# A change to a kernel

A Trainium2 kernel in raw Bass. Each change is traced through the code before it is run; then its result is given, and at the end why.

## The inputs

From the reference program:

~~~python
kernel_name = 'mk_audio_tower_d1_tok_audfeat256_r4_fec024'
~~~

The reference program's inputs, by name, type and shape:

~~~text
x: float32 [64, 125, 16]
L0_tok_W: float32 [64, 256]
L0_tok_b: float32 [64]
L0_tok_gamma: float32 [64]
L0_tok_beta: float32 [64]
L0_attn_Wq: float32 [64, 512]
L0_attn_Wk: float32 [64, 512]
L0_attn_Wv: float32 [64, 512]
L0_attn_Wo: float32 [512, 64]
L0_ffn_gate_w: float32 [64, 16]
L0_ffn_gate_b: float32 [16]
L0_ffn_w1: float32 [16, 64, 128]
L0_ffn_b1: float32 [16, 128]
L0_ffn_w2: float32 [16, 128, 64]
L0_ffn_b2: float32 [16, 64]
L0_ffn_gamma: float32 [64]
L0_ffn_beta: float32 [64]
~~~

## The kernel

This version passes the check below. Parts that the changes do not touch are left out, as marked.

~~~python
from contextlib import ExitStack
import concourse.bass as bass
from concourse import mybir
B, S, FEAT = 64, 125, 16
PATCH, STRIDE = 16, 8
P = (S - PATCH) // STRIDE + 1
D, H, E, F = 64, 8, 16, 128
C = STRIDE * FEAT
Q = P + PATCH // STRIDE - 1
TOK = B * P
T = 112
NT = TOK // T
BT = T // P
HALVES = 2
TH = NT // HALVES
N = TH * T
QUADS = 4
W = T // QUADS
PAD = 32
HP = H // 2
# ... lines 21 to 27 stand in the diff
    ctx = ExitStack()
    with ctx:
        def sb(name, shape, dt=F32):
            return ctx.enter_context(nc.sbuf_tensor(name, shape, dt))
        def sem(name):
# ... lines 33 to 45 stand in the diff
        w1_raw = sb("w1_raw", [128, E, F])
        w2_sb = sb("w2_sb", [128, E, D])
        sel_raw = sb("sel_raw", [2 * E, EP * 128 + 128 + N])
        sel = sb("sel", [2 * E, EP * 128], F32R)
        apart_j, apart_i = sb("apart_j", [2, 128], F32R), sb("apart_i", [2, N], F32R)
        fold = sb("fold", [128, 2, D], F32R)
        a_hi, a_lo = sb("a_hi", [128, HP, 2, D], F32R), sb("a_lo", [128, HP, 2, D], F32R)
        b_hi, b_lo = sb("b_hi", [128, HP, 2, D], F32R), sb("b_lo", [128, HP, 2, D], F32R)
        gw_hi, gw_lo = sb("gw_hi", [128, E], F32R), sb("gw_lo", [128, E], F32R)
# ... lines 55 to 68 stand in the diff
        stack2 = sb("stack2", [T, NT, 2, D], F32R)
        stats = sb("stats", [T, 4, NT, 6])
        mv = sb("mv", [T, 4, NT, 2])
        var = sb("var", [T, 4, NT])
        rstd = sb("rstd", [T, 4, NT])
        mhalf = sb("mhalf", [T, NT])
        xs = sb("xs", [128, NT * QUADS, PAD], F32R)
# ... lines 76 to 78 left out
        att = sb("att", [128, HALVES, TH // 2, 4 * HP, W])
        bd = sb("bd", [128, HALVES, TH // 2, 4 * HP, QUADS, W])
        oT = sb("oT", [128, HALVES, TH // 2 * T])
# ... lines 82 to 87 left out
        at8 = sb("at8", [T, HALVES, TH, 8], mybir.dt.uint32)
        gap = sb("gap", [T, HALVES, 3, TH])
        gs = sb("gs", [T, HALVES, TH, 2 * E], F32R)
        gT = sb("gT", [2 * E, TOK], F32R)
        h1e = sb("h1e", [128, 2, 2, N])
        gbc = sb("gbc", [128, 2, N])
        xT_flat = xT[:, :, :, :].rearrange("c h k n -> c (h k n)")
# ... lines 95 to 132 stand in the diff
            ov = out.rearrange("b p d -> (b p) d").rearrange("(t p) d -> p t d", p=T)
            for h in range(HALVES):
                sp.wait_ge(dve_out, h + 1)
                sp.dma_start(ov[:, h * TH:(h + 1) * TH, :], half(res, h)).then_inc(stored, 16)
# ... lines 137 to 142 stand in the diff
            def inverse_root(n, h):
                pool.wait_ge(dve_var, NORMS.index((n, h)) + 1)
                nc.gpsimd.tensor_tensor(rstd[:, n, h * TH:(h + 1) * TH], var[:, n, h * TH:(h + 1) * TH],
                                        mhalf[:, h * TH:(h + 1) * TH], ALU.pow).then_inc(pool_rstd, 1)
            pool.wait_ge(pool_half, 1)
# ... lines 148 to 175 stand in the diff
                    inverse_root(3, 0)
            inverse_root(3, 1)
        @block.scalar
        def _(act):
            act.dma_start(first[:, :], first_in).then_inc(ld_first, 16)
# ... lines 181 to 211 stand in the diff
                    act.wait_ge(pe_t, HP * h + p + 1)
                    nc.scalar.copy(tT[:, p, h * N:(h + 1) * N], bank[T_BANK[h][p]][:, 0:N]).then_inc(act_t, 1)
            def move_u(h):
                for i in (0, 2):
                    act.wait_ge(pe_u, TH * h + i + 1)
                    nc.scalar.copy(u[:, h * TH + i, :], bank[U_BANK[h][i]][:, :]).then_inc(act_u, 1)
            def sigmoids(h):
                for par in range(2):
                    act.wait_ge(pe_s, 2 * h + par + 1)
                    nc.scalar.activation(att[:, h, :, par * 2 * HP:(par + 1) * 2 * HP, :],
                                         bank[S_BANK[h][par]][:, 0:N].rearrange("p (c a w) -> p c a w", a=2 * HP, w=W),
                                         ACT.Sigmoid, scale=float(D) ** 0.5).then_inc(act_sig, 1)
            def expand(h):
                act.wait_ge(act_sig, 2 * h + 2)
                if h == 0:
# ... lines 227 to 236 stand in the diff
            def move_xs2(h):
                act.wait_ge(pe_xs2, h + 1)
                nc.scalar.copy(xs2[:, h * N:(h + 1) * N], bank[(0, 7)[h]][:, 0:N]).then_inc(act_xs2, 1)
            def gate_weights(h):
# ... lines 241 to 258 stand in the diff
            def hidden(k):
                h, p = STEPS[k]
# ... lines 261 to 267 stand in the diff
                if k >= 2:
                    act.wait_ge(dve_part, k - 1)
                nc.scalar.copy(gbc[:, k % 2, :], bank[6][:, 0:N]).then_inc(act_g, 1)
# ... lines 271 to 277 stand in the diff
            move_gT(0)
            move_gates(0)
            high_part(stack2, xn2, dve_xn2, act_hi2, 1)
            hidden(2)
            move_gates(1)
            move_xs2(1)
            for k in range(3, len(STEPS)):
# ... lines 285 to 292 left out
        def _(dve):
            made = [0]
            def link(ins):
                made[0] += 1
                ins.then_inc(dve_link, 1)
                dve.wait_ge(dve_link, made[0])
            def bcast(row):
# ... lines 300 to 338 stand in the diff
                                        ALU.subtract).then_inc(signal, 1)
            def low(dst, src, high, ready, signal, h):
                dve.wait_ge(high, h + 1)
# ... lines 342 to 357 stand in the diff
                                      bank[4][:, :]).then_inc(dve_xff, 1)
            def move_t(h):
                for p in (1, 3):
                    dve.wait_ge(pe_t, HP * h + p + 1)
                    nc.vector.tensor_copy(tT[:, p, h * N:(h + 1) * N], bank[T_BANK[h][p]][:, 0:N]).then_inc(dve_t, 1)
            def move_u(h):
                for i in (1, 3):
                    dve.wait_ge(pe_u, TH * h + i + 1)
                    nc.vector.tensor_copy(u[:, h * TH + i, :], bank[U_BANK[h][i]][:, :]).then_inc(dve_u, 1)
            def expand(h):
# ... lines 368 to 383 stand in the diff
                dve.wait_ge(pe_lg, h + 1)
                nc.vector.tensor_tensor(lg[:, h, :, :], bank[(6, 7)[h]][0:T, 0:TH * E].rearrange(
                    "p (t e) -> p t e", e=E), bcast(gateb), ALU.add).then_inc(dve_lg, 1)
                dve.wait_ge(dve_lg, h + 1)
                for i in range(TH):
                    last = nc.vector.max(top8[:, h, i, :], lg[:, h, i, :])
                link(last)
                nc.vector.tensor_tensor(gap[:, h, 0, :], top8[:, h, :, 1], top8[:, h, :, 0],
                                        ALU.subtract).then_inc(dve_gap, 1)
                for i in range(TH):
                    last = nc.vector.max_index(at8[:, h, i, :], top8[:, h, i, :], lg[:, h, i, :])
                link(last)
            def spread_gates(h):
# ... lines 397 to 403 left out
                nc.vector.tensor_tensor(gs[:, h, :, E:2 * E], g[:, h, :, :], f32(gs[:, h, :, 0:E]),
                                        ALU.subtract).then_inc(dve_gate, 1)
            def gated(k):
                h, p = STEPS[k]
                dve.wait_ge(pe_o, k + 1)
                dve.wait_ge(act_g, k + 1)
                if p == 0:
                    dst = acc[:, h, :]
# ... lines 412 to 418 stand in the diff
                                               scalar=b12T[:, E + p:E + p + 1], in1=gbc[:, k % 2, :],
                                               op0=ALU.add, op1=ALU.mult).then_inc(dve_part, 1)
            def hidden(k):
                h, p = STEPS[k]
# ... lines 423 to 452 stand in the diff
            hidden(0)
            spread_gates(0)
            hidden(1)
            residual(1)
# ... lines 457 to 459 left out
            low(stack2, xn2, act_hi2, dve_xn2, dve_lo2, 1)
            gated(1)
            for k in range(3, len(STEPS)):
                hidden(k)
                gated(k - 1)
                if k == 4:
                    gates(1)
# ... lines 467 to 493 stand in the diff
                for p in range(HP):
                    last = mm(bank[bk][:, p * 128:(p + 1) * 128], w[:, 0, p, :], w[:, 1, p, :], start=True, stop=True)
                last.then_inc(signal, 1)
            embed(0)
# ... lines 498 to 507 stand in the diff
                mm(bank[4][:, :], fold[:, :, :], xs[:, h * TH * QUADS:(h + 1) * TH * QUADS, :],
                   start=True, stop=True).then_inc(pe_xff, 1)
            def queries(h, p, bk):
                rhs = xs[:, h * TH * QUADS:(h + 1) * TH * QUADS, 0:W]
                mm(bank[bk][:, 0:N], a_hi[:, p, :, :], rhs, start=True, stop=False)
                mm(bank[bk][:, 0:N], a_lo[:, p, :, :], rhs, start=False, stop=True).then_inc(pe_t, 1)
            def values(t, bk):
                lhs = xs[:, t * QUADS:(t + 1) * QUADS, :]
                mm(bank[bk][:, :], lhs, b_hi[:, :, :, :], start=True, stop=False)
                mm(bank[bk][:, :], lhs, b_lo[:, :, :, :], start=False, stop=True).then_inc(pe_u, 1)
            def scores(h, bk):
                for par in range(2):
                    r = slice(par * D, (par + 1) * D)
                    mm(bank[bk[par]][:, 0:N], apart_j[:, :], apart_i[:, :], start=True, stop=True)
                    for i, t in enumerate(tiles(h)):
                        for q in range(QUADS):
                            at = t * T + q * W
                            last = mm(bank[bk[par]][q * PAD:(q + 1) * PAD, i * HP * W:(i + 1) * HP * W],
                                      xff[r, t * QUADS + q, :], tT[r, :, at:at + W], start=False, stop=True,
# ... lines 527 to 550 stand in the diff
                    last = nc.tensor.transpose(bank[bk][:, i * T:(i + 1) * T], f32(stack2[:, t, :, :]),
                                               ident[0:T, 0:T])
                last.then_inc(pe_xs2, 1)
            def gate_logits(h, bk):
                pe.wait_ge(act_xs2, h + 1)
                for i, t in enumerate(tiles(h)):
                    for w, first in ((gw_hi, True), (gw_lo, False)):
# ... lines 558 to 605 stand in the diff
            def layer1(k):
                h, p = STEPS[k]
                if k >= 2:
# ... lines 609 to 615 stand in the diff
            def spread(k):
                h, p = STEPS[k]
                pe.wait_ge(act_gT, h + 1)
                if k:
                    pe.wait_ge(act_g, k)
                mm(bank[6][:, 0:N], sel[:, p * 128:(p + 1) * 128], gT[:, h * N:(h + 1) * N],
                   start=True, stop=True).then_inc(pe_g, 1)
            def layer2(k):
                h, p = STEPS[k]
                pe.wait_ge(act_z, k + 1)
                pe.wait_ge(dve_z, k + 1)
                if k >= 2:
                    pe.wait_ge(dve_part, k - 1)
                for i in range(2):
                    last = mm(bank[4 + k % 2][i * D:(i + 1) * D, 0:N], w2_sb[:, 2 * p + i, :], h1e[:, k % 2, i, :],
                              start=True, stop=True)
                last.then_inc(pe_o, 1)
            def gates_first(h, bk):
                pe.wait_ge(dve_gate, h + 1)
                for i in range(TH):
                    last = nc.tensor.transpose(bank[bk][0:2 * E, i * T:(i + 1) * T], f32(gs[:, h, i, :]),
# ... lines 637 to 649 stand in the diff
            layer1(0)
            tokens_first(1, 7)
            layer1(1)
            pe.wait_ge(ld_w2, 16)
            layer2(0)
            layer1(2)
            gates_first(0, 6)
            layer2(1)
# ... lines 658 to 664 stand in the diff
            gate_logits(1, 7)
            spread(2)
            for k in range(4, len(STEPS)):
# ... lines 668 to 681 stand in the diff
    import concourse.bacc as _bacc
    from concourse import mybir as _mybir
    from concourse.bass_utils import run_bass_kernel_spmd as _run
    v = {n.removeprefix("L0_"): _np.asarray(a) for n, a in inputs.items()}
    f4 = _np.float32
    def spread_rows(a, n=128):
        return _np.broadcast_to(a[None, :], (n, a.shape[0]))
    def by_pair(a):
        return a.reshape(-1, D, HP, 2).transpose(3, 1, 2, 0).reshape(128, HP, -1)
    rows = v["x"].reshape(B, S * FEAT)[:, :Q * C].reshape(B, Q, C)
# ... lines 692 to 702 stand in the diff
        for par in range(2):
            out[par, :, :, par, :] = a.reshape(2, D, HP, D)[par]
        return out.reshape(128, HP, 128)
    wo = v["attn_Wo"].reshape(D, HP, 2, D).transpose(2, 0, 1, 3).reshape(128, HP, D)
    qk_in = _np.stack([_np.tile(by_pair(v["attn_Wq"]), (1, 1, 2)), block_diagonal(by_pair(v["attn_Wk"]))], axis=1)
    vo_in = _np.stack([_np.tile(by_pair(v["attn_Wv"]), (1, 1, 2)), block_diagonal(wo)], axis=1)
    w1_in = _np.tile(v["ffn_w1"].transpose(1, 0, 2), (2, 1, 1))
# ... lines 710 to 727 left out
    res = _run(nc, [arrays], core_ids=[0])
    return res.results[0]["out_dram"]
~~~

## The check

Each version is built for the chip and then run in the instruction-level simulator with its race detector on. The run must end, and the outputs must be finite and agree with the reference within bounds. A version can fail by a data race, a semaphore race, a deadlock, NaN or inf, wrong values, a read of memory that it has not written, or a refusal by the build. The simulator fills memory that was never written with NaN and refuses most reads of bytes that still belong to an earlier tile.

## Change 1, to the kernel above

~~~diff
--- before.py
+++ after.py
@@ -21,7 +21,7 @@
 EP = E // 2
 EPS = 1e-5
 APART = -2.0 ** 100
-ROWS = 6 * D + 2 * E + E + EP
+ROWS = 5 * D + 2 * E + E + EP
 def audio_tower(nc, x_in, first_in, rows_in, qk_in, vo_in, w1_in, w2_in, gate_in, sel_in, out):
     F32, F32R = mybir.dt.float32, mybir.dt.float32r
     ALU, ACT, AX = mybir.AluOpType, mybir.ActivationFunctionType, mybir.AxisListType
@@ -33,13 +33,14 @@
             return ctx.enter_context(nc.semaphore(name))
         def f32(ap):
             return ap.bitcast(F32)
-        first = sb("first", [128, 2 * D + 128])
+        first = sb("first", [128, 2 * D + 128 + D])
         tokwT = first[:, 0:2 * D].rearrange("p (c d) -> p c d", d=D)
         ident = first[:, 2 * D:2 * D + 128]
+        tokb = first[0:1, 2 * D + 128:].unsqueeze(1).broadcast_to([1, TH, D])
         rows = sb("rows", [128, ROWS])
-        tokb, tokg, tokbe, ffng, ffnbe = (rows[0:T, i * D:(i + 1) * D] for i in range(5))
-        gateb, ids = rows[0:T, 5 * D:5 * D + E], rows[0:T, 5 * D + E:5 * D + 2 * E]
-        idup, b12T = rows[:, 5 * D + 2 * E:6 * D + 2 * E], rows[:, 6 * D + 2 * E:]
+        tokg, tokbe, ffng, ffnbe = (rows[0:T, i * D:(i + 1) * D] for i in range(4))
+        gateb, ids = rows[0:T, 4 * D:4 * D + E], rows[0:T, 4 * D + E:4 * D + 2 * E]
+        idup, b12T = rows[:, 4 * D + 2 * E:5 * D + 2 * E], rows[:, 5 * D + 2 * E:]
         qk_w = sb("qk_w", [128, 2, HP, 128])
         vo_w = sb("vo_w", [128, 2, HP, 128])
         gw_raw = sb("gw_raw", [128, E])
@@ -55,14 +56,12 @@
         w1_hi, w1_lo = sb("w1_hi", [128, E, F], F32R), sb("w1_lo", [128, E, F], F32R)
         xT = sb("xT", [128, HALVES, 2, N])
         warm = sb("warm", [128, 1])
-        idle = sb("idle", [128, 512], mybir.dt.bfloat16)
-        yb = sb("yb", [T, NT, D])
+        idle = sb("idle", [128, 128], mybir.dt.bfloat16)
+        ones = sb("ones", [1, T])
         h0 = sb("h0", [T, NT, D])
-        h1 = sb("h1", [T, NT, D])
         xn = sb("xn", [T, NT, D])
         dev = sb("dev", [T, NT, D])
         xn2 = sb("xn2", [T, NT, D])
-        y2 = sb("y2", [T, NT, D])
         h1b = sb("h1b", [T, NT, D])
         res = sb("res", [T, NT, D])
         stack = sb("stack", [T, NT, 2, D], F32R)
@@ -95,38 +94,42 @@
         part = xT_flat[:, 0:2 * N].rearrange("p (i n) -> p i n", n=N)
         acc = xT_flat[:, 2 * N:4 * N].rearrange("p (i n) -> p i n", n=N)
         bank = [ctx.enter_context(nc.psum_tensor(f"bank{i}", [128, 512], F32)) for i in range(8)]
-        ld_x = [sem(f"ld_x{i}") for i in range(HALVES)]
+        ld_x = [sem(f"ld_x{i}") for i in range(3)]
         ld_first, ld_rows, ld_qk, ld_vo, ld_gw, ld_w1, ld_w2, ld_sel = (
             sem(n) for n in ("ld_first", "ld_rows", "ld_qk", "ld_vo", "ld_gw", "ld_w1", "ld_w2", "ld_sel"))
         stored = sem("stored")
-        (pe_y, pe_a, pe_b, pe_xs, pe_xff, pe_t, pe_u, pe_s, pe_av, pe_oT, pe_xs2, pe_lg, pe_gT, pe_z, pe_g, pe_o,
+        (pe_y, pe_a, pe_b, pe_xs, pe_xff, pe_t, pe_u, pe_s, pe_av, pe_h1, pe_xs2, pe_lg, pe_gT, pe_z, pe_g, pe_o,
          pe_fin) = (sem(n) for n in (
-             "pe_y", "pe_a", "pe_b", "pe_xs", "pe_xff", "pe_t", "pe_u", "pe_s", "pe_av", "pe_oT", "pe_xs2", "pe_lg",
+             "pe_y", "pe_a", "pe_b", "pe_xs", "pe_xff", "pe_t", "pe_u", "pe_s", "pe_av", "pe_h1", "pe_xs2", "pe_lg",
              "pe_gT", "pe_z", "pe_g", "pe_o", "pe_fin"))
         (act_a, act_b, act_w1, act_hi, act_xs, act_t, act_u, act_sig, act_bd, act_oT, act_hi2, act_xs2, act_top,
          act_gT, act_z, act_g, act_sel, act_gw) = (sem(n) for n in (
              "act_a", "act_b", "act_w1", "act_hi", "act_xs", "act_t", "act_u", "act_sig", "act_bd", "act_oT",
              "act_hi2", "act_xs2", "act_top", "act_gT", "act_z", "act_g", "act_sel", "act_gw"))
-        (dve_link, dve_idle, dve_zero, dve_y, dve_var, dve_xn, dve_lo, dve_a, dve_b, dve_xff, dve_t, dve_u, dve_bd,
-         dve_h1, dve_xn2, dve_lo2, dve_lg, dve_gap, dve_gate, dve_z, dve_part, dve_out, dve_gw, dve_fold) = (
+        (dve_link, dve_ones, dve_zero, dve_y, dve_var, dve_xn, dve_lo, dve_a, dve_b, dve_xff, dve_t, dve_u, dve_bd,
+         dve_xn2, dve_lo2, dve_lg, dve_gap, dve_gate, dve_z, dve_part, dve_out, dve_gw, dve_fold,
+         dve_h0, dve_xs, dve_fin) = (
              sem(n) for n in (
-                 "dve_link", "dve_idle", "dve_zero", "dve_y", "dve_var", "dve_xn", "dve_lo", "dve_a", "dve_b",
-                 "dve_xff", "dve_t", "dve_u", "dve_bd", "dve_h1", "dve_xn2", "dve_lo2", "dve_lg", "dve_gap",
-                 "dve_gate", "dve_z", "dve_part", "dve_out", "dve_gw", "dve_fold"))
-        pool_pads, pool_bd, pool_half, pool_rstd, pool_w1, pool_acc, pool_h1b = (
-            sem(n) for n in ("pool_pads", "pool_bd", "pool_half", "pool_rstd", "pool_w1", "pool_acc", "pool_h1b"))
+                 "dve_link", "dve_ones", "dve_zero", "dve_y", "dve_var", "dve_xn", "dve_lo", "dve_a", "dve_b",
+                 "dve_xff", "dve_t", "dve_u", "dve_bd", "dve_xn2", "dve_lo2", "dve_lg", "dve_gap",
+                 "dve_gate", "dve_z", "dve_part", "dve_out", "dve_gw", "dve_fold", "dve_h0", "dve_xs", "dve_fin"))
+        pool_idle, pool_pads, pool_bd, pool_half, pool_rstd, pool_w1, pool_acc = (
+            sem(n) for n in ("pool_idle", "pool_pads", "pool_bd", "pool_half", "pool_rstd", "pool_w1", "pool_acc"))
         block = ctx.enter_context(nc.Block())
         def tiles(h):
             return range(h * TH, (h + 1) * TH)
         def half(ap, h):
             return ap[:, h * TH:(h + 1) * TH, :]
         NORMS = [(0, 0), (1, 0), (0, 1), (1, 1), (2, 0), (2, 1), (3, 0), (3, 1)]
+        SUMMED = (EP - 1, EP - 2)
         STEPS = [(h, p) for h in range(HALVES) for p in range(EP)]
         @block.sync
         def _(sp):
-            sp.dma_start(xT[:, 0, :, :], x_in[0]).then_inc(ld_x[0], 16)
+            for c in range(2):
+                cols = slice(c * N // 2, (c + 1) * N // 2)
+                sp.dma_start(xT[:, 0, :, cols], x_in[0][:, :, cols]).then_inc(ld_x[c], 16)
             sp.dma_start(qk_w[:, :, :, :], qk_in).then_inc(ld_qk, 16)
-            sp.dma_start(xT[:, 1, :, :], x_in[1]).then_inc(ld_x[1], 16)
+            sp.dma_start(xT[:, 1, :, :], x_in[1]).then_inc(ld_x[2], 16)
             sp.dma_start(vo_w[:, :, :, :], vo_in).then_inc(ld_vo, 16)
             sp.dma_start(w1_raw[:, :, :], w1_in).then_inc(ld_w1, 16)
             sp.dma_start(w2_sb[:, :, :], w2_in).then_inc(ld_w2, 16)
@@ -137,6 +140,7 @@
             sp.wait_ge(stored, 16 * HALVES)
         @block.gpsimd
         def _(pool):
+            nc.gpsimd.memset(idle[:, :].bitcast(mybir.dt.uint32), 0).then_inc(pool_idle, 1)
             nc.gpsimd.memset(mhalf[:, :], -0.5).then_inc(pool_half, 1)
             nc.gpsimd.memset(f32(xs[:, :, :]), 0.0).then_inc(pool_pads, 1)
             nc.gpsimd.memset(bd[:, 0, :, :, :, :], 0.0).then_inc(pool_bd, 1)
@@ -148,28 +152,23 @@
             w1_chunks = iter(range(8))
             def w1_low(n):
                 for _, c in zip(range(n), w1_chunks):
+                    pool.wait_ge(act_w1, c // 2 + 1)
                     r = slice(c * E // 8, (c + 1) * E // 8)
                     nc.gpsimd.tensor_tensor(w1_lo[:, r, :], w1_raw[:, r, :], f32(w1_hi[:, r, :]),
                                             ALU.subtract).then_inc(pool_w1, 1)
             inverse_root(0, 0)
             inverse_root(1, 0)
-            pool.wait_ge(act_w1, 1)
-            w1_low(1)
             inverse_root(0, 1)
             w1_low(1)
             inverse_root(1, 1)
-            w1_low(6)
+            w1_low(7)
             inverse_root(2, 0)
             inverse_root(2, 1)
-            for h in range(HALVES):
-                pool.wait_ge(dve_h1, h + 1)
-                nc.gpsimd.tensor_tensor(half(h1b, h), half(h1, h), ffnbe.unsqueeze(1).broadcast_to([T, TH, D]),
-                                        ALU.add).then_inc(pool_h1b, 1)
             for k, (h, p) in enumerate(STEPS):
-                if 0 < p < EP - 1:
+                if 0 < p < SUMMED[h]:
                     pool.wait_ge(dve_part, k + 1)
                     if p > 1:
-                        pool.wait_ge(pool_acc, h * (EP - 2) + p - 1)
+                        pool.wait_ge(pool_acc, h * (SUMMED[0] - 1) + p - 1)
                     nc.gpsimd.tensor_tensor(acc[:, h, :], acc[:, h, :], part[:, k % 2, :],
                                             ALU.add).then_inc(pool_acc, 1)
                 if h == 1 and p == 2:
@@ -181,31 +180,34 @@
             act.dma_start(rows[:, :], rows_in).then_inc(ld_rows, 16)
             act.dma_start(gw_raw[:, :], gate_in).then_inc(ld_gw, 16)
             act.dma_start(sel_raw[:, :], sel_in).then_inc(ld_sel, 16)
-            act.wait_ge(dve_idle, 1)
+            act.wait_ge(pool_idle, 1)
             nc.scalar.activation(warm[:, :], idle[:, 0:1], ACT.Sigmoid)
             def folded_high(dst, bk, ready, signal):
                 act.wait_ge(ready, 1)
                 nc.scalar.copy(dst[:, :, :, :], bank[bk][:, :]).then_inc(signal, 1)
-            folded_high(a_hi, 7, pe_a, act_a)
-            act.wait_ge(ld_w1, 16)
-            nc.scalar.copy(w1_hi[:, :, :], w1_raw[:, :, :]).then_inc(act_w1, 1)
-            folded_high(b_hi, 6, pe_b, act_b)
-            act.wait_ge(ld_gw, 16)
-            nc.scalar.copy(gw_hi[:, :], gw_raw[:, :]).then_inc(act_gw, 1)
+            def w1_high(c):
+                act.wait_ge(ld_w1, 16)
+                r = slice(c * E // 4, (c + 1) * E // 4)
+                nc.scalar.copy(w1_hi[:, r, :], w1_raw[:, r, :]).then_inc(act_w1, 1)
             def high_part(dst, src, ready, signal, h):
                 act.wait_ge(ready, h + 1)
                 nc.scalar.copy(dst[:, h * TH:(h + 1) * TH, 0, :], half(src, h)).then_inc(signal, 1)
-            high_part(stack, xn, dve_xn, act_hi, 0)
+            folded_high(a_hi, 7, pe_a, act_a)
             act.wait_ge(ld_sel, 16)
             nc.scalar.copy(apart_j[:, :], sel_raw[0:2, EP * 128:EP * 128 + 128])
             nc.scalar.copy(apart_i[:, :], sel_raw[0:2, EP * 128 + 128:]).then_inc(act_sel, 1)
-            T_BANK = ((0, 1, 7, 6), (6, 7, 3, 5))
-            U_BANK = ((2, 3, 5, 4), (2, 4, 6, 7))
-            S_BANK = ((0, 1), (1, 3))
-            def move_xs(h):
+            folded_high(b_hi, 6, pe_b, act_b)
+            high_part(stack, xn, dve_xn, act_hi, 0)
+            act.wait_ge(ld_gw, 16)
+            nc.scalar.copy(gw_hi[:, :], gw_raw[:, :]).then_inc(act_gw, 1)
+            w1_high(0)
+            T_BANK = ((0, 1, 7, 6), (7, 2, 3, 5))
+            U_BANK = ((2, 3, 5, 4), (7, 2, 3, 5))
+            S_BANK = ((0, 1), (1, 6))
+            def move_xs():
                 act.wait_ge(pool_pads, 1)
-                act.wait_ge(pe_xs, h + 1)
-                nc.scalar.copy(xs[:, h * TH * QUADS:(h + 1) * TH * QUADS, 0:W],
+                act.wait_ge(pe_xs, 1)
+                nc.scalar.copy(xs[:, 0:TH * QUADS, 0:W],
                                bank[2][:, 0:N].rearrange("p (q w) -> p q w", w=W)).then_inc(act_xs, 1)
             def move_t(h):
                 for p in (0, 2):
@@ -227,10 +229,9 @@
                     act.wait_ge(pool_bd, 1)
                 else:
                     act.wait_ge(dve_zero, 1)
-                for tp in range(TH // 2):
-                    for q in (0, 1):
-                        r = slice(q * PAD, (q + 1) * PAD)
-                        nc.scalar.copy(bd[r, h, tp, :, q, :], att[r, h, tp, :, :]).then_inc(act_bd, 1)
+                for tp, q in ((0, 0), (0, 1), (1, 0)):
+                    r = slice(q * PAD, (q + 1) * PAD)
+                    nc.scalar.copy(bd[r, h, tp, :, q, :], att[r, h, tp, :, :]).then_inc(act_bd, 1)
             def move_av(h):
                 act.wait_ge(pe_av, h + 1)
                 nc.scalar.activation(oT[:, h, :], bank[h][:, 0:TH // 2 * T], ACT.Relu).then_inc(act_oT, 1)
@@ -241,18 +242,21 @@
                 act.wait_ge(dve_gap, h + 1)
                 nc.scalar.activation(gap[:, h, 1, :], gap[:, h, 0, :], ACT.Sigmoid, scale=-1.0)
                 nc.scalar.activation(gap[:, h, 2, :], gap[:, h, 0, :], ACT.Sigmoid).then_inc(act_top, 1)
-            move_xs(0)
+            move_xs()
+            high_part(stack, xn, dve_xn, act_hi, 1)
             move_t(0)
             move_u(0)
-            high_part(stack, xn, dve_xn, act_hi, 1)
-            move_xs(1)
+            w1_high(1)
             sigmoids(0)
             expand(0)
             move_t(1)
+            sigmoids(1)
+            expand(1)
             move_av(0)
             move_u(1)
-            sigmoids(1)
-            expand(1)
+            w1_high(2)
+            w1_high(3)
+            nc.scalar.copy(sel[:, :], sel_raw[:, 0:EP * 128]).then_inc(act_sel, 1)
             def move_gT(h):
                 act.wait_ge(pe_gT, h + 1)
                 nc.scalar.copy(gT[:, h * N:(h + 1) * N], bank[(6, 7)[h]][0:2 * E, 0:N]).then_inc(act_gT, 1)
@@ -261,7 +265,7 @@
                 act.wait_ge(pe_z, 2 * k + 1)
                 if k >= 2:
                     act.wait_ge(pe_o, k - 1)
-                nc.scalar.activation(h1e[:, k % 2, 0, :], bank[2 * (k % 2)][:, 0:N], ACT.Relu,
+                nc.scalar.activation(h1e[:, k % 2, 0, :], bank[2 - 2 * (k % 2)][:, 0:N], ACT.Relu,
                                      bias=b12T[:, 2 * p:2 * p + 1]).then_inc(act_z, 1)
             def move_gates(k):
                 act.wait_ge(pe_g, k + 1)
@@ -271,7 +275,6 @@
             high_part(stack2, xn2, dve_xn2, act_hi2, 0)
             move_av(1)
             move_xs2(0)
-            nc.scalar.copy(sel[:, :], sel_raw[:, 0:EP * 128]).then_inc(act_sel, 1)
             hidden(0)
             gate_weights(0)
             hidden(1)
@@ -300,39 +303,53 @@
                 return row.unsqueeze(1).broadcast_to([T, TH, row.shape[-1]])
             def wide(col, n):
                 return col.unsqueeze(2).broadcast_to([T, TH, n])
-            def statistics(n, src, h, gamma=None):
+            def moments(n, src, h):
                 for t in tiles(h):
-                    last = nc.vector.bn_stats(stats[:, n, t, :], src[:, t, :])
+                    last = nc.vector.bn_stats(stats[:, n, t, :], src(t))
                 link(last)
                 for t in tiles(h):
                     last = nc.vector.bn_aggr(mv[:, n, t, :], stats[:, n, t, :])
                 link(last)
                 nc.vector.tensor_scalar(var[:, n, h * TH:(h + 1) * TH], mv[:, n, h * TH:(h + 1) * TH, 1], EPS, None,
                                         ALU.add).then_inc(dve_var, 1)
-                last = nc.vector.tensor_tensor(half(dev, h), half(src, h),
-                                               wide(mv[:, n, h * TH:(h + 1) * TH, 0], D), ALU.subtract)
-                if gamma is not None:
-                    link(last)
-                    last = nc.vector.tensor_tensor(half(dev, h), half(dev, h), bcast(gamma), ALU.mult)
-                link(last)
+            def centre(n, src, h):
+                return nc.vector.tensor_tensor(half(dev, h), src, wide(mv[:, n, h * TH:(h + 1) * TH, 0], D),
+                                               ALU.subtract)
+            def centre_scaled(n, src, gamma, h):
+                for t in tiles(h):
+                    last = nc.vector.scalar_tensor_tensor(out=dev[:, t, :], in0=src(t), scalar=mv[:, n, t, 0:1],
+                                                          in1=gamma, op0=ALU.subtract, op1=ALU.mult)
+                return last
             def normalise(n, dst, h):
                 dve.wait_ge(pool_rstd, NORMS.index((n, h)) + 1)
                 return nc.vector.tensor_tensor(half(dst, h), half(dev, h),
                                                wide(rstd[:, n, h * TH:(h + 1) * TH], D), ALU.mult)
-            nc.vector.memset(idle[:, :].bitcast(mybir.dt.uint32), 0).then_inc(dve_idle, 1)
+            def normalise_add(n, dst, addend, h):
+                dve.wait_ge(pool_rstd, NORMS.index((n, h)) + 1)
+                for t in tiles(h):
+                    last = nc.vector.scalar_tensor_tensor(out=dst[:, t, :], in0=dev[:, t, :],
+                                                          scalar=rstd[:, n, t:t + 1], in1=addend(t),
+                                                          op0=ALU.mult, op1=ALU.add)
+                return last
+            def bank_tile(bk):
+                return lambda t: bank[bk][0:T, t % TH * D:(t % TH + 1) * D]
+            def bank_half(bk):
+                return bank[bk][0:T, 0:TH * D].rearrange("p (t d) -> p t d", d=D)
+            nc.vector.memset(ones[:, :], 1.0).then_inc(dve_ones, 1)
             nc.vector.memset(bd[:, 1, :, :, :, :], 0.0).then_inc(dve_zero, 1)
             dve.wait_ge(ld_rows, 16)
             nc.vector.tensor_copy(fold[:, :, :], idup.unsqueeze(1).broadcast_to([128, 2, D])).then_inc(dve_fold, 1)
-            def embed(h):
+            def embed_moments(h):
                 dve.wait_ge(pe_y, h + 1)
-                nc.vector.tensor_tensor(half(yb, h), bank[2 + h][0:T, 0:TH * D].rearrange("p (t d) -> p t d", d=D),
-                                        bcast(tokb), ALU.add).then_inc(dve_y, 1)
+                moments(0, bank_tile(2 + h), h)
+            def embed_centre(h):
+                centre_scaled(0, bank_tile(2 + h), tokg, h).then_inc(dve_y, 1)
+            def embed_norm(h):
                 dve.wait_ge(dve_y, h + 1)
-                statistics(0, yb, h, gamma=tokg)
-            def embed_norm(h):
-                link(normalise(0, h0, h))
-                link(nc.vector.tensor_tensor(half(h0, h), half(h0, h), bcast(tokbe), ALU.add))
-                statistics(1, h0, h)
+                normalise_add(0, h0, lambda t: tokbe, h).then_inc(dve_h0, 1)
+                dve.wait_ge(dve_h0, h + 1)
+                moments(1, lambda t: h0[:, t, :], h)
+                link(centre(1, half(h0, h), h))
             def folded_low(lo, hi, bk, ready, signal):
                 dve.wait_ge(ready, 1)
                 nc.vector.tensor_tensor(lo[:, :, :, :], bank[bk][:, :], f32(hi[:, :, :, :]),
@@ -342,16 +359,24 @@
                 dve.wait_ge(ready, h + 1)
                 nc.vector.tensor_tensor(dst[:, h * TH:(h + 1) * TH, 1, :], half(src, h),
                                         f32(dst[:, h * TH:(h + 1) * TH, 0, :]), ALU.subtract).then_inc(signal, 1)
-            embed(0)
+            embed_moments(0)
+            embed_centre(0)
             embed_norm(0)
+            embed_moments(1)
+            normalise(1, xn, 0).then_inc(dve_xn, 1)
+            embed_centre(1)
+            low(stack, xn, act_hi, dve_xn, dve_lo, 0)
             folded_low(a_lo, a_hi, 7, act_a, dve_a)
-            normalise(1, xn, 0).then_inc(dve_xn, 1)
-            embed(1)
-            low(stack, xn, act_hi, dve_xn, dve_lo, 0)
+            embed_norm(1)
             folded_low(b_lo, b_hi, 6, act_b, dve_b)
-            embed_norm(1)
-            T_BANK = ((0, 1, 7, 6), (6, 7, 3, 5))
-            U_BANK = ((2, 3, 5, 4), (2, 4, 6, 7))
+            normalise(1, xn, 1).then_inc(dve_xn, 1)
+            T_BANK = ((0, 1, 7, 6), (7, 2, 3, 5))
+            U_BANK = ((2, 3, 5, 4), (7, 2, 3, 5))
+            def move_xs():
+                dve.wait_ge(pool_pads, 1)
+                dve.wait_ge(pe_xs, 2)
+                nc.vector.tensor_copy(xs[:, TH * QUADS:2 * TH * QUADS, 0:W],
+                                      bank[6][:, 0:N].rearrange("p (q w) -> p q w", w=W)).then_inc(dve_xs, 1)
             def move_xff(h):
                 dve.wait_ge(pe_xff, h + 1)
                 nc.vector.tensor_copy(xff[:, h * TH * QUADS:(h + 1) * TH * QUADS, :],
@@ -368,16 +393,15 @@
                 dve.wait_ge(act_sig, 2 * h + 2)
                 if h == 0:
                     dve.wait_ge(pool_bd, 1)
-                for tp in range(TH // 2):
-                    for q in (2, 3):
-                        r = slice(q * PAD, (q + 1) * PAD)
-                        nc.vector.tensor_copy(bd[r, h, tp, :, q, :], att[r, h, tp, :, :]).then_inc(dve_bd, 1)
+                for tp, q in ((0, 2), (0, 3), (1, 1), (1, 2), (1, 3)):
+                    r = slice(q * PAD, (q + 1) * PAD)
+                    nc.vector.tensor_copy(bd[r, h, tp, :, q, :], att[r, h, tp, :, :]).then_inc(dve_bd, 1)
             def residual(h):
-                dve.wait_ge(pe_oT, h + 1)
-                nc.vector.tensor_tensor(half(h1, h), bank[(5, 7)[h]][0:T, 0:TH * D].rearrange("p (t d) -> p t d", d=D),
-                                        half(h0, h), ALU.add).then_inc(dve_h1, 1)
-                dve.wait_ge(dve_h1, h + 1)
-                statistics(2, h1, h)
+                bk = (4, 7)[h]
+                dve.wait_ge(pe_h1, h + 1)
+                moments(2, bank_tile(bk), h)
+                centre(2, bank_half(bk), h)
+                link(nc.vector.tensor_tensor(half(h1b, h), bank_half(bk), bcast(ffnbe), ALU.add))
             def second_norm(h):
                 normalise(2, xn2, h).then_inc(dve_xn2, 1)
             def gates(h):
@@ -412,7 +436,7 @@
                 else:
                     dst = part[:, k % 2, :]
                     if p > 2:
-                        dve.wait_ge(pool_acc, h * (EP - 2) + p - 2)
+                        dve.wait_ge(pool_acc, h * (SUMMED[0] - 1) + p - 2)
                     elif p > 0 and h:
                         dve.wait_ge(pe_fin, 1)
                 nc.vector.scalar_tensor_tensor(out=dst, in0=bank[4 + k % 2][:, 0:N],
@@ -423,30 +447,28 @@
                 dve.wait_ge(pe_z, 2 * k + 2)
                 if k >= 2:
                     dve.wait_ge(pe_o, k - 1)
-                nc.vector.tensor_scalar(h1e[:, k % 2, 1, :], bank[2 * (k % 2) + 1][:, 0:N],
+                nc.vector.tensor_scalar(h1e[:, k % 2, 1, :], bank[3 - 2 * (k % 2)][:, 0:N],
                                         b12T[:, 2 * p + 1:2 * p + 2], 0.0, ALU.add, ALU.max).then_inc(dve_z, 1)
-            def finish_statistics(h):
+            def finish_moments(h):
                 dve.wait_ge(pe_fin, h + 1)
-                link(nc.vector.tensor_tensor(half(y2, h), bank[7][0:T, 0:TH * D].rearrange("p (t d) -> p t d", d=D),
-                                             half(xn2, h), ALU.add))
-                statistics(3, y2, h, gamma=ffng)
+                moments(3, bank_tile(7), h)
+                centre_scaled(3, bank_tile(7), ffng, h).then_inc(dve_fin, 1)
+                dve.wait_ge(dve_fin, h + 1)
             def finish(h):
-                link(normalise(3, y2, h))
-                dve.wait_ge(pool_h1b, h + 1)
-                nc.vector.tensor_tensor(half(res, h), half(y2, h), half(h1b, h), ALU.add).then_inc(dve_out, 1)
+                normalise_add(3, res, lambda t: h1b[:, t, :], h).then_inc(dve_out, 1)
+            low(stack, xn, act_hi, dve_xn, dve_lo, 1)
             move_t(0)
             move_xff(0)
-            normalise(1, xn, 1).then_inc(dve_xn, 1)
             move_u(0)
-            low(stack, xn, act_hi, dve_xn, dve_lo, 1)
+            move_xs()
             expand(0)
             move_t(1)
             move_xff(1)
             dve.wait_ge(act_gw, 1)
             nc.vector.tensor_tensor(gw_lo[:, :], gw_raw[:, :], f32(gw_hi[:, :]), ALU.subtract).then_inc(dve_gw, 1)
+            expand(1)
+            residual(0)
             move_u(1)
-            residual(0)
-            expand(1)
             second_norm(0)
             low(stack2, xn2, act_hi2, dve_xn2, dve_lo2, 0)
             gates(0)
@@ -467,27 +489,31 @@
                 if k == 6:
                     spread_gates(1)
                 if k == EP + 1:
-                    finish_statistics(0)
+                    finish_moments(0)
                 if k == EP + 4:
                     finish(0)
             gated(len(STEPS) - 1)
-            finish_statistics(1)
+            finish_moments(1)
             finish(1)
         @block.tensor
         def _(pe):
             mm = nc.tensor.matmul
-            def keep_warm(n):
+            def keep_warm(n, bk=5):
                 for _ in range(n):
-                    mm(bank[5][:, :], idle[:, 0:128], idle[:, :], start=True, stop=True)
-            pe.wait_ge(dve_idle, 1)
-            keep_warm(5)
+                    mm(bank[bk][:, :], idle[:, :], idle[:, :].unsqueeze(1).broadcast_to([128, 4, 128]),
+                       start=True, stop=True)
+            pe.wait_ge(pool_idle, 1)
+            keep_warm(7)
             pe.wait_ge(ld_first, 16)
+            pe.wait_ge(dve_ones, 1)
+            for h in range(HALVES):
+                mm(bank[2 + h][0:T, 0:TH * D], ones[:, :], tokb, start=True, stop=True)
             def embed(h):
-                pe.wait_ge(ld_x[h], 16)
                 for i in range(TH):
+                    pe.wait_ge(ld_x[2 if h else i // 2], 16)
                     for c in range(2):
                         last = mm(bank[2 + h][0:T, i * D:(i + 1) * D], xT[:, h, c, i * T:(i + 1) * T],
-                                  tokwT[:, c, :], start=(c == 0), stop=(c == 1))
+                                  tokwT[:, c, :], start=False, stop=(c == 1), skip_group_check=True)
                 last.then_inc(pe_y, 1)
             def fold_weights(w, bk, loaded, signal):
                 pe.wait_ge(loaded, 16)
@@ -498,10 +524,10 @@
             fold_weights(qk_w, 7, ld_qk, pe_a)
             embed(1)
             fold_weights(vo_w, 6, ld_vo, pe_b)
-            def features_first(h):
+            def features_first(h, bk):
                 pe.wait_ge(dve_lo, h + 1)
                 for i, t in enumerate(tiles(h)):
-                    last = nc.tensor.transpose(bank[2][:, i * T:(i + 1) * T], f32(stack[:, t, :, :]),
+                    last = nc.tensor.transpose(bank[bk][:, i * T:(i + 1) * T], f32(stack[:, t, :, :]),
                                                ident[0:T, 0:T])
                 last.then_inc(pe_xs, 1)
             def rejoin(h):
@@ -527,24 +553,26 @@
                                       skip_group_check=True,
                                       tile_position=(par * D, q * PAD))
                     last.then_inc(pe_s, 1)
-            def attend(h):
-                for tp in range(TH // 2):
-                    pe.wait_ge(act_bd, 2 * (2 * h + tp + 1))
-                    pe.wait_ge(dve_bd, 2 * (2 * h + tp + 1))
-                    for hd in range(H):
-                        for i in range(2):
-                            t = 2 * tp + i
-                            row = ((hd % 2) * 2 + i) * HP + hd // 2
-                            last = mm(bank[h][i * D:(i + 1) * D, tp * T:(tp + 1) * T],
-                                      u[:, h * TH + t, hd * D:(hd + 1) * D],
-                                      bd[:, h, tp, row, :, :], start=(hd == 0), stop=(hd == H - 1))
-                last.then_inc(pe_av, 1)
+            def attend(h, tp):
+                pe.wait_ge(act_bd, 3 * h + (2, 3)[tp])
+                pe.wait_ge(dve_bd, 5 * h + (2, 5)[tp])
+                for hd in range(H):
+                    for i in range(2):
+                        t = 2 * tp + i
+                        row = ((hd % 2) * 2 + i) * HP + hd // 2
+                        last = mm(bank[h][i * D:(i + 1) * D, tp * T:(tp + 1) * T],
+                                  u[:, h * TH + t, hd * D:(hd + 1) * D],
+                                  bd[:, h, tp, row, :, :], start=(hd == 0), stop=(hd == H - 1))
+                if tp == TH // 2 - 1:
+                    last.then_inc(pe_av, 1)
             def tokens_first(h, bk):
+                pe.wait_ge(dve_h0, h + 1)
+                mm(bank[bk][0:T, 0:TH * D], ident[0:T, 0:T], half(h0, h), start=True, stop=True)
                 pe.wait_ge(act_oT, h + 1)
                 for tp in range(TH // 2):
-                    last = nc.tensor.transpose(bank[bk][0:T, tp * 128:(tp + 1) * 128],
-                                               oT[:, h, tp * T:(tp + 1) * T], ident)
-                last.then_inc(pe_oT, 1)
+                    last = mm(bank[bk][0:T, tp * 128:(tp + 1) * 128], oT[:, h, tp * T:(tp + 1) * T], ident,
+                              start=False, stop=True, skip_group_check=True)
+                last.then_inc(pe_h1, 1)
             def features_first2(h, bk):
                 pe.wait_ge(dve_lo2, h + 1)
                 for i, t in enumerate(tiles(h)):
@@ -558,48 +586,51 @@
                         last = mm(bank[bk][0:T, i * E:(i + 1) * E], xs2[:, t * T:(t + 1) * T], w[:, :],
                                   start=first, stop=not first)
                 last.then_inc(pe_lg, 1)
-            keep_warm(4)
+            keep_warm(9)
             pe.wait_ge(dve_y, 1)
-            features_first(0)
+            features_first(0, 2)
             pe.wait_ge(dve_a, 1)
             pe.wait_ge(act_xs, 1)
             queries(0, 0, 0)
             queries(0, 1, 1)
             queries(0, 2, 7)
+            pe.wait_ge(dve_b, 1)
+            queries(0, 3, 6)
             pe.wait_ge(dve_fold, 1)
             rejoin(0)
-            pe.wait_ge(dve_b, 1)
-            queries(0, 3, 6)
             pe.wait_ge(dve_y, 2)
             for i, bk in ((0, 2), (1, 3), (2, 5)):
                 values(i, bk)
-            pe.wait_ge(dve_xff, 1)
-            values(3, 4)
             pe.wait_ge(act_t, 2)
             pe.wait_ge(dve_t, 2)
             pe.wait_ge(act_sel, 1)
+            pe.wait_ge(dve_xff, 1)
             scores(0, (0, 1))
+            values(3, 4)
+            features_first(1, 6)
             pe.wait_ge(act_u, 1)
-            features_first(1)
+            pe.wait_ge(dve_u, 1)
+            pe.wait_ge(dve_xs, 1)
+            queries(1, 0, 7)
+            queries(1, 1, 2)
+            queries(1, 2, 3)
             pe.wait_ge(act_u, 2)
+            queries(1, 3, 5)
             pe.wait_ge(dve_u, 2)
-            pe.wait_ge(act_xs, 2)
-            for p, bk in enumerate((6, 7, 3, 5)):
-                queries(1, p, bk)
             rejoin(1)
-            attend(0)
+            attend(0, 0)
             pe.wait_ge(dve_xff, 2)
-            pe.wait_ge(act_t, 3)
-            pe.wait_ge(dve_t, 3)
-            for i, bk in enumerate((2, 4, 6, 7)):
-                values(TH + i, bk)
             pe.wait_ge(act_t, 4)
             pe.wait_ge(dve_t, 4)
-            tokens_first(0, 5)
-            scores(1, (1, 3))
+            scores(1, (1, 6))
+            attend(0, 1)
+            for i, bk in enumerate((7, 2, 3, 5)):
+                values(TH + i, bk)
+            tokens_first(0, 4)
             pe.wait_ge(act_u, 4)
             pe.wait_ge(dve_u, 4)
-            attend(1)
+            attend(1, 0)
+            attend(1, 1)
             features_first2(0, 0)
             pe.wait_ge(dve_gw, 1)
             gate_logits(0, 6)
@@ -609,7 +640,7 @@
                     pe.wait_ge(act_z, k - 1)
                     pe.wait_ge(dve_z, k - 1)
                 for i in range(2):
-                    z = bank[2 * (k % 2) + i][:, 0:N]
+                    z = bank[2 - 2 * (k % 2) + i][:, 0:N]
                     rhs = xs2[:, h * N:(h + 1) * N]
                     mm(z, w1_hi[:, 2 * p + i, :], rhs, start=True, stop=False)
                     mm(z, w1_lo[:, 2 * p + i, :], rhs, start=False, stop=True).then_inc(pe_z, 1)
@@ -637,13 +668,17 @@
                                                ident[0:T, 0:T])
                 last.then_inc(pe_gT, 1)
             def collect(h):
-                pe.wait_ge(pool_acc, (h + 1) * (EP - 2))
-                k = (h + 1) * EP - 1
-                pe.wait_ge(dve_part, k + 1)
-                for i in range(TH):
-                    mm(bank[7][0:T, i * D:(i + 1) * D], acc[:, h, i * T:(i + 1) * T], idup, start=True, stop=False)
-                    last = mm(bank[7][0:T, i * D:(i + 1) * D], part[:, k % 2, i * T:(i + 1) * T], idup,
-                              start=False, stop=True)
+                mm(bank[7][0:T, 0:TH * D], ident[0:T, 0:T], half(xn2, h), start=True, stop=True)
+                for p in [-1] + list(range(SUMMED[h], EP)):
+                    k = h * EP + p
+                    if p < 0:
+                        pe.wait_ge(pool_acc, SUMMED[0] - 1 + h * (SUMMED[1] - 1))
+                    else:
+                        pe.wait_ge(dve_part, k + 1)
+                    for i in range(TH):
+                        src = acc[:, h, i * T:(i + 1) * T] if p < 0 else part[:, k % 2, i * T:(i + 1) * T]
+                        last = mm(bank[7][0:T, i * D:(i + 1) * D], src, idup, start=False, stop=True,
+                                  skip_group_check=True)
                 last.then_inc(pe_fin, 1)
             pe.wait_ge(pool_w1, 8)
             pe.wait_ge(act_oT, 2)
@@ -658,7 +693,7 @@
             pe.wait_ge(act_sel, 2)
             spread(0)
             layer1(3)
-            pe.wait_ge(dve_h1, 2)
+            pe.wait_ge(dve_xn2, 2)
             features_first2(1, 7)
             spread(1)
             layer2(2)
@@ -668,14 +703,14 @@
                 layer1(k)
                 if k == EP - 1:
                     gates_first(1, 7)
+                spread(k - 1)
                 layer2(k - 1)
-                spread(k - 1)
                 if k == EP + 1:
                     pe.wait_ge(act_gT, 2)
                     collect(0)
+            spread(len(STEPS) - 1)
             layer2(len(STEPS) - 1)
-            spread(len(STEPS) - 1)
-            pe.wait_ge(dve_var, NORMS.index((3, 0)) + 1)
+            pe.wait_ge(dve_fin, 1)
             collect(1)
 def kernel(**inputs):
     import numpy as _np
@@ -692,11 +727,11 @@
     patches = _np.stack([rows[:, c:c + P] for c in range(2)])
     x_in = patches.reshape(2, HALVES, N, C).transpose(1, 3, 0, 2)
     first = _np.concatenate([v["tok_W"].reshape(D, 2, C).transpose(2, 1, 0).reshape(C, 2 * D),
-                             _np.eye(128, dtype=f4)], axis=1)
+                             _np.eye(128, dtype=f4), spread_rows(v["tok_b"])], axis=1)
     idup = _np.tile(_np.eye(D, dtype=f4), (2, 1))
     b2_pairs = v["ffn_b2"].reshape(EP, 2 * D).T
     rows_in = _np.concatenate(
-        [spread_rows(v[n]) for n in ("tok_b", "tok_gamma", "tok_beta", "ffn_gamma", "ffn_beta", "ffn_gate_b")]
+        [spread_rows(v[n]) for n in ("tok_gamma", "tok_beta", "ffn_gamma", "ffn_beta", "ffn_gate_b")]
         + [spread_rows(_np.arange(E, dtype=f4)), idup, v["ffn_b1"].T, b2_pairs], axis=1)
     def block_diagonal(a):
         out = _np.zeros((2, D, HP, 2, D), f4)
~~~

### Trace

1. The diff, in order.
   - `ROWS` is `5*D+...`. `first` grows to 320 columns with `tokb` at 256:320; `rows` views shift by `D`.
   - `idle` shrinks to [128,128]; `ones` [1,112] is new; `yb`, `h1`, `y2` go.
   - Semaphores: `ld_x` has three; `pe_h1`, `dve_ones`, `dve_h0`, `dve_xs`, `dve_fin`, `pool_idle` arrive; `pe_oT`, `dve_idle`, `dve_h1`, `pool_h1b` go. `SUMMED = (7, 6)`.
   - SP: the first x load is split by columns.
   - Pool: memset of `idle`, per-chunk `act_w1` waits, h1b work dropped, accumulation range changed.
   - ACT: reordered, `w1_high` in four pieces, new `T_BANK`/`U_BANK`/`S_BANK`, `bd` split 3/5, `hidden` banks swapped.
   - DVE: moments and centre read PSUM directly; `normalise_add`; half 1 `move_xs`.
   - PE: bias by matmul, residual sums in PSUM, banks reassigned, `attend` split, spread before layer2, new `collect`.
   - Host: `first` gains `tok_b`; `rows_in` loses it.

2. Layouts. T=112, TH=4, N=448, D=64, EP=8. `rows_in` is four D blocks, gate_b (16), ids (16), idup (64), b1 (16), b2 (8), matching `4*D`, `4*D+E`, `4*D+2*E`, `5*D+2*E`. `first` is 128+128+64=320. The `dve_` tuple has 26 targets and 26 names, the pool one 7 and 7. SBUF falls. These close.

3. Embedding. Does `start=False` add onto a defined value? `mm(bank[2 + h][0:T, 0:TH * D], ones[:, :], tokb, start=True...)` covers columns 0–255 on four quadrants. The Trainium skill's PSUM page says this clears the bank's bits there and sets those columns, so later flagless matmuls add. Sources: `ld_first` and `dve_ones` are waited. Columns 0:224 and 224:448 match tiles 0,1 and 2,3 through `ld_x[i // 2]`; half 1 uses `ld_x[2]`. Correct.

4. First norms on DVE. `moments` links stats and mv; `centre_scaled` has one PSUM tensor, a scalar pointer and SBUF gamma, so the one-PSUM-input limit holds. `dve_y` is waited before `dev` is read, `dve_h0` before `h0`. The var order is (0,0),(1,0),(0,1),(1,1), as `NORMS`. The centre in `embed_norm` overwrites `dev` only after the same engine's earlier reads.

5. Can Pool's `w1_low(1)` before `inverse_root(1, 1)` close a cycle? Chunk 0 needs `act_w1` 1. ACT reaches `w1_high(0)` after pe_a, sel, pe_b, `dve_xn` 1. DVE gives `dve_xn` 1 after rstd 2, already issued; pe_b follows `embed(1)`, which waits only on DMA. `low` for half 0 needs `act_hi` 1, also earlier on ACT. No cycle. The remaining chunks need `act_w1` up to 4, after ACT's `move_u(1)`; that needs values(1), which precede every wait on `pool_rstd` 5.

6. Banks through attention.
   - features_first(0,2): bank 2 was read by centre, `dve_y` 1.
   - queries(0) on 0,1,7,6: 7 freed by `dve_a`, 6 by `dve_b`.
   - values(0..2) on 2,3,5: `act_xs` 1, `dve_y` 2, warm-up only. values(3,4): `dve_xff` 1.
   - features_first(1,6): T_BANK[0][3]=6, read by DVE, `dve_t` 2.
   - queries(1) on 7,2,3,5: `act_t` 2, `act_u` 1, `dve_u` 1, `act_u` 2 respectively. rejoin(1) on 4: `dve_u` 2.
   - scores(1,(1,6)): bank 1 was read by the sigmoid before `act_bd` 2; bank 6 by `move_xs`, `dve_xs` 1.
   - values(1) on 7,2,3,5: `act_t` 4, `dve_t` 4. tokens_first(0,4): `dve_xff` 2.
   Consumers use the same tuples. Each reuse has a wait after the reader.

7. Is `attend` counting the right pieces? ACT writes (0,0),(0,1),(1,0), DVE (0,2),(0,3),(1,1),(1,2),(1,3). tp 0 needs 2 and 2, tp 1 needs 3 and 5; half 1 adds 3 and 5. All sixteen pieces are covered. Bank 0 is overwritten only after `act_bd` 2, which follows both sigmoids. tp 1's start clears bits, but tp 0's sums are complete and stay as data.

8. Progress there. DVE order is low(1), move_t(0), move_xff(0), move_u(0), move_xs, expand(0), move_t(1), move_xff(1), gw_lo, expand(1), residual(0), move_u(1). ACT does move_xs and high_part(1) first, so there `act_hi` 2 needs `pool_pads` 1, pe_xs 1 and `dve_xn` 2. PE's features_first(1,6) needs `dve_lo` 2, then move_xs gets pe_xs 2. residual(0) waits pe_h1 1, issued before PE waits `dve_u` 4. No cycle.

9. Residual. `tokens_first` puts h0 by identity with start, then adds oT.T at columns tp*128; tile 2tp+i lands at the same columns as h0. DVE makes moments, centre and h1b from banks 4 and 7, one PSUM tensor each, and the link follows. layer2(0) reuses bank 4 after `dve_z` 1, which DVE issues after residual(0). features_first2(1,7) waits `dve_xn2` 2, after residual(1). Lines 457–459 are left out, so the exact place of second_norm(1) is unseen; high_part and low for stack2 need it anyway.

10. FFN banks. layer1(k) uses 2,3 for even k and 0,1 for odd; ACT reads `2 - 2*(k%2)`, DVE `3 - 2*(k%2)`, which agree. For k=0, banks 2,3 are freed by `dve_u` 4 and `act_u` 4; for k=1, bank 0 by act_xs2 1 and bank 1 by `act_oT` 2. spread(k-1) ahead of layer2(k-1) needs `act_g` k-1, whose copy depends on dve_part k-3, from layer2(k-4), already issued. At k=9, spread(8) needs `act_gT` 2; gates_first(1,7) was issued at k=7. ACT's loop tail is left out.

11. Accumulation counts. Half 0: Pool adds p=1..6, six. Half 1: p=1..5, five. `collect` waits 6 and 11. DVE for p=7, half 1, waits 6+5=11, p=5's add in the same slot. At k=9, part[1] was read by collect(0) at k=7's value, and `pe_fin` 1 guards it. At k=10, part[0] held p=6, added before collect(0). collect(1) reads part[0] at dve_part 15 and part[1] at 16, after which nothing overwrites them.

12. `collect` in bank 7: collect(0) follows `act_gT` 2; collect(1) follows `dve_fin` 1, signalled by the last bank-7 read for half 0. The identity matmul starts over columns 0–255 and the rest add. collect(0) needs dve_part 8 and gated(9) needs its result; gated(7) precedes it on DVE. rstd(3,0) follows Pool's k=10 add, needing gated(10), which DVE issues before finish(0) at k=12. No deadlock.

13. Neighbours: `idle` is written by Pool and both readers wait `pool_idle`. The warm-up matmul's zero-step moving operand is bf16 with 512 columns into bank 5, which values later restarts. Legal.

14. Weighing: no fault met in the printed lines. The riskiest new access is scores(1) into bank 6 after DVE's xs copy; `pe.wait_ge(dve_xs, 1)` closes it. The residue is the unseen lines and the builder's handling of the new operands. The forecast is a pass.

Verdict before the run: it passes the check (chance of passing: 86 in 100).

### Result

The version passed the check.

## Why change 1 passed

A near version failed with a semaphore race:

~~~text
SemaphoreRace: PE (I-702) waits for semaphore $100 ld_x0 >= 16, which can be met by SP (I-52) (incremented it to 16) and also by SP (I-53) (incremented it to 32): on hardware the wait may pass after either.
~~~

From that version to this one:

~~~diff
--- before.py
+++ after.py
@@ -95,5 +95,5 @@
         acc = xT_flat[:, 2 * N:4 * N].rearrange("p (i n) -> p i n", n=N)
         bank = [ctx.enter_context(nc.psum_tensor(f"bank{i}", [128, 512], F32)) for i in range(8)]
-        ld_x = [sem(f"ld_x{i}") for i in range(HALVES)]
+        ld_x = [sem(f"ld_x{i}") for i in range(3)]
         ld_first, ld_rows, ld_qk, ld_vo, ld_gw, ld_w1, ld_w2, ld_sel = (
             sem(n) for n in ("ld_first", "ld_rows", "ld_qk", "ld_vo", "ld_gw", "ld_w1", "ld_w2", "ld_sel"))
@@ -128,7 +128,7 @@
             for c in range(2):
                 cols = slice(c * N // 2, (c + 1) * N // 2)
-                sp.dma_start(xT[:, 0, :, cols], x_in[0][:, :, cols]).then_inc(ld_x[0], 16)
+                sp.dma_start(xT[:, 0, :, cols], x_in[0][:, :, cols]).then_inc(ld_x[c], 16)
             sp.dma_start(qk_w[:, :, :, :], qk_in).then_inc(ld_qk, 16)
-            sp.dma_start(xT[:, 1, :, :], x_in[1]).then_inc(ld_x[1], 16)
+            sp.dma_start(xT[:, 1, :, :], x_in[1]).then_inc(ld_x[2], 16)
             sp.dma_start(vo_w[:, :, :, :], vo_in).then_inc(ld_vo, 16)
             sp.dma_start(w1_raw[:, :, :], w1_in).then_inc(ld_w1, 16)
@@ -511,5 +511,5 @@
             def embed(h):
                 for i in range(TH):
-                    pe.wait_ge(ld_x[h], 32 if h == 0 and i >= 2 else 16)
+                    pe.wait_ge(ld_x[2 if h else i // 2], 16)
                     for c in range(2):
                         last = mm(bank[2 + h][0:T, i * D:(i + 1) * D], xT[:, h, c, i * T:(i + 1) * T],
~~~

The place that could most easily have broken is the split load of the first half of x. Change 1 turns one DMA into two, `sp.dma_start(xT[:, 0, :, cols], x_in[0][:, :, cols]).then_inc(ld_x[c], 16)`, and SP waits for nothing between them. PE starts tiles 0 and 1 as soon as columns 0:224 are in.

The near version put both increments on `ld_x[0]` and waited for 16, then 32. The message names I-702 waiting for `ld_x0 >= 16`, met by I-52 (to 16) and also by I-53 (to 32). On hardware the wait may pass after either.

The rule is in the message and in the Trainium skill's DMA page: a DMA's engines post their increments independently, so two DMAs in flight on one semaphore can together fill a count before the first has landed. That page asks for one semaphore per in-flight slot.

Here `for i in range(3)` makes three semaphores. `pe.wait_ge(ld_x[2 if h else i // 2], 16)` takes `ld_x[0]` for tiles 0 and 1, `ld_x[1]` for tiles 2 and 3, and `ld_x[2]` for half 1. Each has one DMA, so 16 means that DMA has fully landed.

The trace in hindsight. The forecast was right. Step 3 decided it: it matched columns 0:224 and 224:448 to `ld_x[i // 2]` and half 1 to `ld_x[2]`, but did not say why one shared semaphore would fail.

Step 14 ranks "scores(1) into bank 6" as riskiest; that wait holds, yet the near version's fault lay in the x load.

In step 5, `w1_high(2)` and `w1_high(3)` do stand after ACT's `move_u(1)`. In step 11, `gated(9)` does wait for `pe_fin` 1 before it overwrites part[1], and the counts 6 and 11 stand.

Step 9 rested on left-out lines 457 to 459, step 10 on the unseen end of ACT's loop; the pass settles both for the simulator.

To carry over. When one DMA is split into several in flight together and a consumer waits for the pieces separately, check that each piece has its own semaphore, since a shared count does not say which piece has landed.
